# A change to a kernel

A Trainium2 kernel in raw Bass. Each change is traced through the code before it is run; then its result is given, and at the end why.

## The inputs

From the reference program:

~~~python
kernel_name = 'mk_flamingo_gated_d4_seqx_r8_2cd954'
~~~

The reference program's inputs, by name, type and shape:

~~~text
x: float32 [32, 64, 256]
ctx_2048: float32 [32, 64, 256]
mask_BxS2_bk0: bool [32, 64]
g_xattn: float32 [4]
g_ffn: float32 [4]
L0_ffn_gate_w: float32 [8, 256]
L0_ffn_w1: float32 [8, 256, 176]
L0_ffn_w3: float32 [8, 256, 176]
L0_ffn_w2: float32 [8, 176, 256]
L0_ffn_sw1: float32 [256, 352]
L0_ffn_sw3: float32 [256, 352]
L0_ffn_sw2: float32 [352, 256]
L1_xattn_Wq: float32 [256, 256]
L1_xattn_Wg: float32 [256, 256]
L1_xattn_bg: float32 [256]
L1_xattn_Wkv: float32 [512, 256]
L1_xattn_Wo: float32 [256, 256]
L1_ffn_router_w: float32 [8, 256]
L1_ffn_gate_w: float32 [8, 512, 256]
L1_ffn_up_w: float32 [8, 512, 256]
L1_ffn_down_w: float32 [8, 256, 512]
L2_xattn_Wq: float32 [256, 256]
L2_xattn_Wk: float32 [64, 256]
L2_xattn_Wv: float32 [64, 256]
L2_xattn_Wfc: float32 [256, 256]
L2_xattn_bfc: float32 [256]
L2_ffn_W1: float32 [7, 256, 256]
L2_ffn_Wg: float32 [7, 256, 256]
L2_ffn_W2: float32 [7, 256, 256]
L2_ffn_Ws1: float32 [256, 256]
L2_ffn_Wsg: float32 [256, 256]
L2_ffn_Ws2: float32 [256, 256]
L2_ffn_gate_w: float32 [256, 7]
L2_ffn_gate_b: float32 [7]
L2_ffn_biases: float32 [7]
L3_xattn_decay: float32 []
L3_xattn_W_in: float32 [256, 256]
L3_xattn_b_in: float32 [256]
L3_xattn_W_out: float32 [256, 256]
L3_xattn_b_out: float32 [256]
L3_xattn_gamma: float32 [256]
L3_xattn_beta: float32 [256]
L3_ffn_w1: float32 [1024, 256]
L3_ffn_w2: float32 [256, 1024]
~~~

## The kernel

This version passes the check below. Parts that the changes do not touch are left out, as marked.

~~~python
from contextlib import ExitStack
import numpy as np
import concourse.bass as bass
from concourse import mybir
ACT = mybir.ActivationFunctionType
ALU = mybir.AluOpType
AX = mybir.AxisListType
F32 = mybir.dt.float32
F32R = mybir.dt.float32r
BF16 = mybir.dt.bfloat16
F16 = mybir.dt.float16
I32 = mybir.dt.int32
# ... lines 13 to 15 left out
P = 128
D = 256
DC = D // P
BATCH, SEQ = 32, 64
TOK = BATCH * SEQ
TILES = TOK // P
BT = 4
BLK = BT * P
# ... lines 24 to 40 left out
def build_program(nc, io):
    ctx = ExitStack()
    with ctx:
        def sb(name, shape, dt=F32):
            return ctx.enter_context(nc.sbuf_tensor(name, shape, dt))
        def sem(name):
            return ctx.enter_context(nc.semaphore(name))
        def sems(prefix, names):
            return [sem(prefix + "_" + name) for name in names.split()]
        X = sb("resid", [P, TILES, D])
# ... lines 51 to 72 left out
        whi_at = nc.sbuf_base
        whi = sb("whi", [P, 2, SPLIT], F32R)
        wlo_at = nc.sbuf_base
        wlo = sb("wlo", [P, 2, SPLIT], F32R)
        ahi = sb("ahi", [P, 2, BLK], F32R)
# ... lines 78 to 84 stand in the diff
            def __init__(self):
                self.at = 0
            def __call__(self, *shape, dt=F32):
                n = int(np.prod(shape))
# ... lines 89 to 119 left out
        def hold(eng, s, value):
            eng.wait_ge(s, value)
            eng.sem_inc(passed, 1)
# ... lines 123 to 171 left out
        def make_norm(sublayer, parts=None, split=None, turn=0):
# ... lines 173 to 198 left out
            def vector_tile(dve, t, k, into):
# ... lines 200 to 204 left out
                dve.tensor_scalar(into, x_tile(t), flat(ln_mv[:, ds(t, 1), 0:1]), ln_rstd[:, ds(t, 1)],
                                  ALU.subtract, ALU.mult).then_inc(n.xn, 1)
# ... lines 207 to 209 left out
            def vector_rest(dve, i, at=0):
                for c in range(DC):
                    dve.wait_ge(n.hi, (n.first_tp + i) * DC + c + 1)
                    dve.tensor_tensor(flat(xlo[:, c:c + 1, ds(i * BLK, BLK)]), bank[at + c][:, :],
                                      flat(xhi[:, c:c + 1, ds(i * BLK, BLK)]).bitcast(F32),
                                      ALU.subtract).then_inc(n.lo, 1)
# ... lines 216 to 222 left out
            def scalar(act, i, at=0):
                for c in range(DC):
                    act.wait_ge(n.tp, (n.first_tp + i) * DC + c + 1)
                    to = flat(xhi[:, c:c + 1, ds(i * BLK, BLK)]) if parts is None else parts[:, c, :]
                    act.activation(to, bank[at + c][:, :], ACT.Copy).then_inc(n.hi, 1)
# ... lines 228 to 237 left out
        def make_scan():
# ... lines 239 to 245 left out
            def gpsimd(pool):
                pool.memset(of_row, 0.0).then_inc(scan.masks, 1)
                for h in range(2):
                    pool.wait_ge(scan.masks, 1 + h)
                    pool.affine_select(out=of_row, in_=of_row, compare_op=ALU.not_equal, fill=1.0,
                                       base=1 - SEQ * (h + 1), pattern=[[1, SEQ]], channel_multiplier=1).then_inc(scan.masks, 1)
# ... lines 252 to 283 left out
        RING = 4
        ctx_here = sems("ctx_here", "0 1 2 3")
        RING_LOADS = 16 * TILES // RING
        def inside(t):
            return not isinstance(t, int) or 0 <= t < TILES
# ... lines 289 to 292 left out
        def layer0_attention(before, done):
# ... lines 294 to 298 left out
            prob, probT = lay(2, P), lay(2, P)
            low_max, bias, total, inv, scale = lay(RING), lay(2), lay(RING), lay(2), lay(2)
# ... lines 301 to 307 left out
            SOFT, BARRED, CASTS_FROM = 2, 16e30, 6
            IN, SCORE, TURN, OUT = bank[0:2], bank[2:4], bank[4:6], bank[6:8]
            def sync(sp):
                for i in range(BLOCKS):
                    if i:
                        x_sync(sp, i)
                    sp.dma_start(context[:, i * BT:(i + 1) * BT, :], block_of(io["ctx_2048"], i)).then_inc(s.ctx[i], 16)
# ... lines 315 to 317 left out
            def gpsimd(pool):
# ... lines 319 to 322 left out
                pool.affine_select(out=flat_same, in_=flat_same, compare_op=ALU.is_equal, fill=0.0, base=0,
                                   pattern=[[0, TILES], [-1, 2], [0, SEQ]], channel_multiplier=1).then_inc(s.same, 1)
                by_half = half_of.rearrange("h (b j) -> h b j", b=2)
                pool.affine_select(out=by_half, in_=by_half, compare_op=ALU.is_equal, fill=0.0, base=0,
                                   pattern=[[-1, 2], [0, SEQ]], channel_multiplier=1).then_inc(s.same, 1)
# ... lines 328 to 330 left out
            def scalar_in(act, t, k):
# ... lines 332 to 334 left out
                act.activation(flat(inT[:, k % 2]), IN[k % 2][:, :], ACT.Copy).then_inc(s.inT, 1)
            def scalar(act):
                scalar_in(act, 0, 0)
                def step(t, k):
                    j = k % 2
                    if inside(t - 2):
# ... lines 341 to 343 left out
                        act.activation(probT[:, j, :], TURN[j][:, 0:P], ACT.Copy, scale=gates[:, 0:1]).then_inc(s.probT, 1)
                    if inside(t + 1):
                        scalar_in(act, t + 1, k + 1)
                    if inside(t):
                        act.wait_ge(s.soft, t * SOFT + SOFT)
                        if t >= 2:
                            act.wait_ge(s.probT_ps, t - 1)
                        act.activation(prob[:, j, :], SCORE[j][:, 0:P], ACT.Exp, scale=D ** -0.5, bias=bias[:, j:j + 1],
                                       accum_out=total[:, k:k + 1]).then_inc(s.exp, 1)
# ... lines 353 to 359 left out
            def vector(dve):
# ... lines 361 to 378 left out
                def step(t, k):
# ... lines 380 to 383 left out
                    if inside(t):
                        dve.wait_ge(s.score_ps, t + 1)
                        if t >= 2:
                            dve.wait_ge(s.exp, t - 1)
# ... lines 388 to 443 left out
        def make_router(name, use, lay, experts, w_rows, dram_w, dram_b=None, dram_bias=None):
# ... lines 445 to 523 left out
        def make_ternary():
            w = Names()
            E, I = 8, 512
            w.MAT = MAT = I * D // P
            HALF = MAT // 2
# ... lines 529 to 541 left out
            def half(v, i, m, h):
# ... lines 543 to 545 left out
            def sync(sp, i, matrices=range(3)):
                for m in matrices:
                    name = ("L1_ffn_gate_w", "L1_ffn_up_w", "L1_ffn_down_w")[m]
                    src = io[name][expert(i)].rearrange("(a p) k -> p a k", p=P)
                    to = raw_m[slot_of[i]][:, m, :].rearrange("p (a k) -> p a k", k=I if m == 2 else D)
# ... lines 551 to 572 left out
            def vector(dve, i, op):
                m, h, x = w.OPS[op]
                n = expert(i)
                to, src = half(w.tern[:, n], i, m, h), half(raw_m[slot_of[i]], i, m, h)
# ... lines 577 to 633 left out
        IN_RING, OUT_RING, AHEAD_IN = 7, 4, 4
        ROW = D + 2
# ... lines 636 to 651 left out
        def make_sorter(E, K, NT, EACH, use, gate, router, small, lay, p, rows, columns, biased, everywhere=False):
# ... lines 653 to 658 left out
            at_tile, pad_place, slot, pad = lay(NT), lay(NT), lay(NT), lay(NT)
# ... lines 660 to 665 left out
            prob, key = (lay(TILES, E), lay(TILES, E)) if biased else (None, logits)
# ... lines 667 to 832 left out
        PAIRS, BACK_PAIRS = TILES // 2, ((0, 1), (1, 2), (2, 4), (4, 8))
        def make_sorted_rows(name, E, K):
            g = Names()
            g.K, g.NT = K, K * TILES + E - 1
            g.sorted = nc.dram_tensor(name + "_sorted", (g.NT * P, ROW), F32, kind="Internal").ap()
            g.tokens = nc.dram_tensor(name + "_tokens", (TOK, D), F32, kind="Internal").ap()
            g.outputs = nc.dram_tensor(name + "_outputs", (K * TOK + g.NT * P, D), F32, kind="Internal").ap()
# ... lines 840 to 859 left out
        def clear_sync(sp, g):
            rows = g.sorted.rearrange("(j p) w -> p j w", p=P)
# ... lines 862 to 864 left out
        def sorted_experts(name, sublayer, split, turn, gate, before, done, g, experts, top, inner, shared_inner, router_args, at,
                           load_shared, load_routed, steps_at, beside):
            E, K, I, SI, NT = experts, top, inner, shared_inner, g.NT
# ... lines 868 to 871 left out
            NC = len(chunks)
            UNITS = BLOCKS * NC
# ... lines 874 to 919 left out
            got = over(name + "_got", work_at, -2048, [P, IN_RING, ROW])
# ... lines 921 to 988 left out
            def sync(sp):
# ... lines 990 to 1000 left out
                for t in range(TILES):
# ... lines 1002 to 1007 left out
                    rows = g.tokens[t * P:(t + 1) * P, :].unsqueeze(1).to_broadcast([P, K, D])
# ... lines 1009 to 1022 left out
                rows = g.outputs[0:K * TOK, :].rearrange("(k c q p) d -> c k p q d", k=K, q=2, p=P)
# ... lines 1024 to 1082 left out
            def scalar(act):
# ... lines 1084 to 1110 left out
                for j in range(NT + 2):
# ... lines 1112 to 1124 left out
                    if j >= 2:
# ... lines 1126 to 1129 left out
                        act.activation(y_out[:, i % OUT_RING, :], bank[6 + i % 2][:, 0:D], ACT.Copy,
                                       scale=got[:, i % IN_RING, D + 1:D + 2]).then_inc(s.out, 1)
# ... lines 1132 to 1387 left out
        def layer0_experts(before, done):
# ... lines 1389 to 1406 left out
            def lines(name):
                rows = over(name + "_lines", work_at, -2048, [P, 3, 2, ROW])
# ... lines 1409 to 1432 left out
        def layer1_attention(before, done):
            HEADS = 16
            HD = D // HEADS
            HC = P // HD
            AUG = P + HC
# ... lines 1438 to 1463 left out
            IN, KEYQ, VAL, SUM, NUM, OUT = bank[0], bank[1], bank[2], (bank[3], bank[4]), bank[5], bank[6]
# ... lines 1465 to 1548 left out
            def vector(dve):
# ... lines 1550 to 1558 left out
                def step(t, k):
# ... lines 1560 to 1582 left out
                    if inside(t - 1):
                        dve.wait_ge(s.num, t)
                        got = NUM[:, 0:DC * AUG].rearrange("p (c a) -> p c a", c=DC)
# ... lines 1586 to 1609 left out
            def tensor(pe):
# ... lines 1611 to 1623 left out
                def step(t, k):
# ... lines 1625 to 1628 left out
                    if inside(t - 1):
# ... lines 1630 to 1632 left out
                        for b in range(2):
                            rows = slice(b * SEQ, (b + 1) * SEQ)
# ... lines 1635 to 1655 left out
                    if inside(t - 1):
                        hold(pe, s.sum, t * 2)
                        for b in range(2):
                            rows = slice(b * SEQ, (b + 1) * SEQ)
# ... lines 1660 to 1682 left out
        def make_quant(use, lay, scratch, dst):
# ... lines 1684 to 1688 left out
            shifted = scratch.rearrange("p (j k d) -> p j k d", j=2, k=BT)
# ... lines 1690 to 1721 left out
        def layer1_experts(before, done):
            E, K, I = 8, 2, 512
            IC = I // P
            NT = K * TILES + E - 1
            MAT, EACH = ternary.MAT, 3 * ternary.MAT
            ROW = D // 2 + 1
            GATE, UP, DOWN = 0, 1, 2
            FIRST_ROWS, LEAD = 8, 14
            tokens = nc.dram_tensor("f1_tokens", (TOK, ROW), F32, kind="Internal").ap()
            outputs = nc.dram_tensor("f1_outputs", (K * TOK + NT * P, D), F32, kind="Internal").ap()
# ... lines 1732 to 1745 left out
            PAIRS = (NT + 1) // 2
# ... lines 1747 to 1752 left out
            got = over("f1_got", work_at, 0, [P, NT, ROW])
# ... lines 1754 to 1756 left out
            rows = [over(f"f1_rows{k}", work_at, 8448 + k * TILES * P // 2, [P, TILES, P], F16)[:, :, :] for k in range(K)]
# ... lines 1758 to 1765 left out
            shifted = over("f1_shifted", xhi_at, 4352, [P, 2, I])
# ... lines 1767 to 1845 left out
            def scalar_shift(act, j):
# ... lines 1847 to 1849 left out
                act.activation(shifted[:, j % 2, :], prod[:, j % 4, :], ACT.Copy, scale=rate[:, j:j + 1], bias=MAGIC).then_inc(s.shifted, 1)
# ... lines 1851 to 1855 left out
            def scalar_out(act, j):
                act.wait_ge(s.down, j + 1)
                act.wait_ge(s.pair, j // 2 + 1)
                if j >= OUT_RING:
                    act.wait_ge(gone[j % FLIGHT], gone_up_to(j - OUT_RING))
                act.activation(y_out[:, j % OUT_RING, :], bank[7][:, 0:D], ACT.Copy, scale=out_scale[:, j:j + 1]).then_inc(s.out, 1)
            def scalar(act):
# ... lines 1863 to 1873 left out
                for q in range(3 * E):
                    scalar_weights(act, q)
                    if q == 5:
                        act.wait_ge(router.soft, 2)
                        act.activation(sorter.ex[:, 1:K, :], sorter.ex[:, 1:K, :], ACT.Exp).then_inc(router.exp, 1)
# ... lines 1879 to 1899 left out
            def vector_rows(dve, i):
# ... lines 1901 to 1915 left out
                dve.tensor_scalar(row_out[:, i % 2, :, 0:D // 2].bitcast(BF16), rounded[:, i % 2, :, :], MAGIC, None, ALU.subtract).then_inc(p.rowed, 1)
# ... lines 1917 to 1935 left out
            def vector_tile(dve, link, j):
# ... lines 1937 to 1942 left out
                if j >= 4:
                    dve.wait_ge(s.shifted, j - 3)
# ... lines 1945 to 1948 left out
                dve.tensor_reduce(peak[:, j:j + 1], prod[:, j % 4, :], AX.X, ALU.max, apply_absolute_value=True).then_inc(s.peak, 1)
                if j % 2 or j + 1 == NT:
# ... lines 1951 to 1954 left out
                    dve.tensor_tensor(out_scale[:, two], unit[:, two], out_factor[:, two], ALU.mult).then_inc(s.pair, 1)
# ... lines 1956 to 2024 left out
            def tensor_turn(pe, j):
                pe.wait_ge(s.shifted, j + 1)
# ... lines 2027 to 2078 left out
        def layer2_attention(before, done):
            HEADS, GROUPS, HD = 32, 8, 8
            GD = GROUPS * HD
            PAIRS = HEADS // GROUPS // 2
            UNITS = BATCH * PAIRS
            QB = 4
# ... lines 2085 to 2087 left out
            PARTS = BATCH // QB
            PT = QB * SEQ // P
            SLOTS = 2 * QB
            ROUND = SLOTS * PAIRS
            SC = GROUPS * SEQ // P
            AUG = 16
            lay = Layout()
            wqT, wkT, wvT, wfT = lay(DC, 2, P), lay(DC, P), lay(DC, GD), lay(2, D)
# ... lines 2096 to 2107 stand in the diff
            s = Names()
            (
                s.fold, s.group, s.ones, s.bias, s.biased, s.ctx_ps, s.cT, s.x_ps, s.xT, s.kv_ps, s.kT,
                s.vblk, s.q_ps, s.qT, s.kblk, s.score, s.top, s.shifted, s.exp, s.probT_ps, s.probT, s.readT_ps, s.readT, s.read, s.inv, s.att, s.attT_ps,
                s.attT, s.out
            ) = late.of("fold group ones bias biased ctx_ps cT x_ps xT kv_ps kT vblk q_ps qT kblk score top "
                     "shifted exp probT_ps probT readT_ps readT read inv att attT_ps attT out")
            was = count_weights(loaded=16 * 5, turned=1, ready=2 * DC + 4)
            raw = over("a2_raw", work_at, ternary.slot_at[0], [P, 9 * D])
            raw_q, raw_f = raw[:, 0:2 * D].rearrange("p (a k) -> p a k", a=2), raw[:, 2 * D:4 * D].rearrange("p (a k) -> p a k", a=2)
# ... lines 2118 to 2124 stand in the diff
                for x in range(ROUND):
                    step(0, x)
                with eng.Fori(0, UNITS // ROUND - 2) as i:
                    for x in range(ROUND, 2 * ROUND):
                        step(i, x)
                for x in range(UNITS - ROUND, UNITS + last):
# ... lines 2131 to 2136 stand in the diff
                sp.wait_ge(whole_used.tern_signal, whole_used.tern)
                sp.dma_start(raw_q, io["L2_xattn_Wq"].rearrange("(a p) k -> p a k", p=P)).then_inc(weight.loaded, 16)
                sp.dma_start(raw_f, io["L2_xattn_Wfc"].rearrange("(a p) k -> p a k", p=P)).then_inc(weight.loaded, 16)
                sp.dma_start(raw_k[0:GD, :], io["L2_xattn_Wk"]).then_inc(weight.loaded, 16)
                sp.dma_start(raw_v[0:GD, :], io["L2_xattn_Wv"]).then_inc(weight.loaded, 16)
# ... lines 2142 to 2145 left out
            def early_vector(dve):
                dve.memset(vblk.rearrange("p b c a -> p (b c a)"), 0.0).then_inc(s.ones, 1)
                dve.wait_ge(s.ones, 1)
                for half in range(2):
                    rows = slice(half * SEQ, (half + 1) * SEQ)
                    dve.memset(vblk[rows, :, :, half * AUG + HD], 1.0).then_inc(s.ones, 1)
# ... lines 2152 to 2154 left out
            def sync(sp):
                tiles = io["ctx_2048"].rearrange("b s d -> (b s) d").rearrange("(t p) d -> t p d", p=P)
                layer2_weights.sync_first(sp)
                for i in range(1, TILES // RING):
                    for k in range(RING):
                        sp.wait_ge(s.ctx_ps, (i - 1) * (RING // PT) + k // PT + 1)
                        sp.dma_start(ctx_in[:, k, :], tiles[i * RING + k]).then_inc(ctx_here[k], 16)
# ... lines 2162 to 2168 stand in the diff
            def gpsimd(pool):
                flat_band = band.rearrange("p h g -> p (h g)")
                pool.memset(flat_band, 1.0).then_inc(s.group, 1)
                pool.wait_ge(s.group, 1)
                pool.affine_select(out=flat_band, in_=flat_band, compare_op=ALU.is_ge, fill=0.0, base=0,
                                   pattern=[[-HD, 2 * GROUPS]], channel_multiplier=1).then_inc(s.group, 1)
                pool.wait_ge(s.group, 2)
                pool.affine_select(out=flat_band, in_=flat_band, compare_op=ALU.is_ge, fill=0.0, base=HD - 1,
                                   pattern=[[HD, 2 * GROUPS]], channel_multiplier=-1).then_inc(s.group, 1)
# ... lines 2178 to 2195 stand in the diff
                    layer1_tail.combined(pool, 2 * h + 2)
                    if h == PARTS - 1:
                        pool.sem_clear(early.range)
                    norm.gpsimd_pair(pool, h)
# ... lines 2200 to 2214 left out
            def scalar_context(act, h, at):
                act.wait_ge(s.ctx_ps, h + 1)
                for c in range(DC):
                    got = IN[:, c * QB * SEQ:(c + 1) * QB * SEQ].rearrange("p (b t) -> p b t", b=QB)
                    act.activation(cT[:, c], got.unsqueeze(2).to_broadcast([P, QB, 2, SEQ]), ACT.Copy).then_inc(s.cT, 1)
# ... lines 2220 to 2223 left out
            def scalar_first_queries(act, e):
                act.wait_ge(s.q_ps, e + 1)
                act.activation(qT[:, 2 * e:2 * e + 2, :].rearrange("p b (m t) -> p m b t", m=2),
                               FIRST_QUERIES[e][:, 0:2 * P].rearrange("p (m b t) -> p m b t", m=2, b=2), ACT.Copy).then_inc(s.qT, 1)
            def scalar_tokens(act, h, at):
                act.wait_ge(s.x_ps, h + 2)
                act.activation(flat(xT), IN[:, :], ACT.Copy).then_inc(s.xT, 1)
            def scalar_keys(act, h, at):
                act.wait_ge(s.kv_ps, h + 1)
                if not isinstance(h, int) or h:
                    act.wait_ge(s.kblk, h * QB)
                act.activation(flat(kT), IN[:, 0:QB * SEQ], ACT.Copy).then_inc(s.kT, 1)
                got = IN[:, QB * SEQ:].rearrange("p (b c g d) -> p b c g d", b=QB, c=SC, g=2)
                for half in range(2):
                    rows = slice(half * SEQ, (half + 1) * SEQ)
                    act.activation(vblk[rows, at * QB:(at + 1) * QB, :, half * AUG:half * AUG + HD], got[rows, :, :, half, :], ACT.Copy).then_inc(s.vblk, 1)
            def scalar_queries(act, h, at):
                act.wait_ge(s.q_ps, h + 2)
                act.activation(qT[:, at * QB:(at + 1) * QB, :].rearrange("p b (m t) -> p m b t", m=2),
                               IN[:, :].rearrange("p (m b t) -> p m b t", m=2, b=QB), ACT.Copy).then_inc(s.qT, 1)
# ... lines 2244 to 2265 left out
            def scalar(act):
                act.wait_ge(weight.loaded, was.loaded + 16 * 5)
                for a in range(DC):
                    cols = raw_f[:, a, :].rearrange("p (g q m d) -> p m q g d", g=GROUPS, q=PAIRS, m=2)
                    for m in range(2):
                        act.activation(fold_f[:, a, m, :].rearrange("p (q g d) -> p q g d", q=PAIRS, g=GROUPS), cols[:, m], ACT.Copy).then_inc(s.fold, 1)
                act.wait_ge(weight.turned, was.turned + 1)
                for c in range(DC):
                    cols = bank[0][:, c * D:(c + 1) * D].rearrange("p (g q m d) -> p m q g d", g=GROUPS, q=PAIRS, m=2)
                    for m in range(2):
                        act.activation(wqT[:, c, m, :].rearrange("p (q g d) -> p q g d", q=PAIRS, g=GROUPS), cols[:, m], ACT.Copy).then_inc(weight.ready, 1)
                act.activation(flat(wfT), bank[1][:, :], ACT.Copy).then_inc(weight.ready, 1)
                for half in range(2):
                    act.activation(wkT[:, :, half * GD:(half + 1) * GD], bank[2][:, 0:DC * GD].rearrange("p (c k) -> p c k", c=DC), ACT.Copy).then_inc(weight.ready, 1)
                act.activation(flat(wvT), bank[2][:, DC * GD:2 * DC * GD], ACT.Copy).then_inc(weight.ready, 1)
                act.wait_ge(s.ones, 3)
                for stage in (scalar_context, scalar_keys):
                    stage(act, 0, 0)
                for stage in (scalar_first_tokens, scalar_first_queries):
                    for e in range(PT):
                        stage(act, e)
# ... lines 2287 to 2293 stand in the diff
                    if x % 4 == 0 and inside(i, x - 8, UNITS):
                        act.wait_ge(s.attT_ps, nth(i, x - 8, TILE_U) + 1)
                        act.activation(attendedT, OUT[:, 0:2 * P].rearrange("p (b m t) -> p m b t", b=2, m=2), ACT.Copy).then_inc(s.attT, 1)
                    if 1 <= x % PART <= 4 and inside(i, x + PART, UNITS):
                        scalar_stages[x % PART - 1](act, nth(i, x, PART) + 1, (x // PART + 1) % 2)
                    if x % 2 == 0 and inside(i, x - 2, UNITS):
                        act.wait_ge(s.readT_ps, nth(i, x - 2, BATCH_U) + 1)
                        act.activation(readT[:, (x - 2) // 2 % 2, :], READ[:, 0:PAIRS * P], ACT.Copy).then_inc(s.readT, 1)
# ... lines 2302 to 2306 left out
            def vector(dve):
# ... lines 2308 to 2313 left out
                layer1_tail.combine_tile(dve, UP_FRONT - 1)
                def step(i, x):
                    if x % PART == 0 and inside(i, x + PART, UNITS):
                        for e in range(PT):
# ... lines 2318 to 2343 stand in the diff
                        hold(dve, done, before[1] + t + 1)
# ... lines 2345 to 2351 stand in the diff
                    hold(pe, s.qT, h + 1)
                for e in range(PT):
                    k = at * PT + e
                    hold(pe, ctx_here[k], RING_LOADS + h * 8 - at * 8 + 16)
                for c in range(DC):
                    for e in range(PT):
                        tp = pe.transpose(IN[:, (c * PT + e) * P:(c * PT + e + 1) * P], ctx_in[:, at * PT + e, c * P:(c + 1) * P], ident[:, :])
                tp.then_inc(s.ctx_ps, 1)
            def tensor_first_tokens(pe, e):
                hold(pe, norm.xn, norm.first * BT + e + 1)
                if e == 0:
                    pe.wait_ge(s.kT, 1)
# ... lines 2364 to 2373 left out
            def tensor_tokens(pe, h, at):
                hold(pe, norm.xn, norm.first * BT + h * PT + PT)
                hold(pe, s.cT, h * DC + DC)
                for c in range(DC):
                    for e in range(PT):
                        tp = pe.transpose(IN[:, (c * PT + e) * P:(c * PT + e + 1) * P], xn[:, at * PT + e, c * P:(c + 1) * P], ident[:, :])
                tp.then_inc(s.x_ps, 1)
            def tensor_keys(pe, h, at):
                if isinstance(h, int) and h == 0:
# ... lines 2383 to 2385 left out
                for c in range(DC):
                    pe.matmul(IN[:, 0:QB * SEQ], wkT[:, c, :], cT[:, c, :, 0, :], start=c == 0, stop=c == DC - 1)
                for b in range(QB):
                    for c in range(DC):
                        to = QB * SEQ + b * GD
                        mm = pe.matmul(IN[:, to:to + GD], cT[:, c, b].rearrange("p h t -> p (h t)"), wvT[:, c, :], start=c == 0, stop=c == DC - 1)
                mm.then_inc(s.kv_ps, 1)
            def tensor_queries(pe, h, at):
                hold(pe, s.vblk, h * 2 + 2)
                for m in range(2):
                    for c in range(DC):
                        mm = pe.matmul(IN[:, m * QB * SEQ:(m + 1) * QB * SEQ], wqT[:, c, m, :], xT[:, c, :], start=c == 0, stop=c == DC - 1)
# ... lines 2398 to 2416 stand in the diff
                for c in range(DC):
                    for a in range(DC):
                        pe.transpose(bank[0][:, c * D + a * P:c * D + (a + 1) * P], raw_q[:, a, c * P:(c + 1) * P], ident[:, :])
                for m in range(2):
                    for a in range(DC):
                        pe.transpose(bank[1][:, m * D + a * P:m * D + (a + 1) * P], fold_f[:, a, m, :], ident[:, :])
                for j, w in enumerate((raw_k, raw_v)):
                    for c in range(DC):
                        at = (j * DC + c) * GD
                        tp = pe.transpose(bank[2][:, at:at + GD], w[0:GD, c * P:(c + 1) * P], ident[0:GD, 0:GD])
                tp.then_inc(weight.turned, 1)
                pe.wait_ge(weight.ready, was.ready + 2 * DC + 4)
                for stage in (tensor_context, tensor_keys):
                    stage(pe, 0, 0)
                for e in range(PT):
# ... lines 2432 to 2438 stand in the diff
                        B = nth(i, x - 1, BATCH_U)
                        hold(pe, s.probT, i * ROUND + x)
                        if pair == 0 and (not isinstance(B, int) or B):
                            hold(pe, s.readT, B)
                        for c in range(SC):
                            mm = pe.matmul(READ[c * 2 * AUG:(c + 1) * 2 * AUG, pair * P:(pair + 1) * P], vblk[:, slot, c, :],
                                           probT[:, (x - 1) % 2, c * P:(c + 1) * P], start=True, stop=True, skip_group_check=True)
                        if pair == PAIRS - 1:
                            mm.then_inc(s.readT_ps, 1)
                    if inside(i, x, UNITS):
                        hold(pe, s.exp, i * ROUND + x + 1)
# ... lines 2450 to 2457 stand in the diff
                        if not isinstance(t, int) or t:
                            hold(pe, done, before[1] + t)
                        for j in range(2):
                            for m in range(PAIRS):
                                at = (j * PAIRS + m) * P
                                tp = pe.transpose(OUT[:, at:at + P], readT[:, j, m * P:(m + 1) * P], ident[:, :])
                        tp.then_inc(s.read, 1)
                    if x % 4 == 3 and inside(i, x - 7, UNITS):
                        hold(pe, s.att, nth(i, x - 7, TILE_U) + 1)
                        for j in range(2):
                            tp = pe.transpose(OUT[:, j * P:(j + 1) * P], attended[:, j], ident[:, :])
                        tp.then_inc(s.attT_ps, 1)
                    if x % 4 == 0 and inside(i, x - 8, UNITS):
                        hold(pe, s.attT, nth(i, x - 8, TILE_U) + 1)
                        for m in range(2):
                            mm = pe.matmul(OUT[:, 2 * P:2 * P + D], attendedT[:, m].rearrange("p b t -> p (b t)"), wfT[:, m, :], start=m == 0, stop=m == 1)
                        mm.then_inc(s.out, 1)
                    if x in ENTRY_TURNS:
# ... lines 2476 to 2481 stand in the diff
            E, K, I = 7, 3, 256
            IC = I // P
            NT = K * TILES + E - 1
            UP_COLS, DOWN_AT = 2 * I, DC * 2 * I
            EACH = DOWN_AT + IC * D
            UNITS = BLOCKS * IC
# ... lines 2488 to 2490 left out
            GATHERS = 8
            GATE = gates[:, 6:7]
            tokens = nc.dram_tensor("f2_tokens", (TOK, D), F32, kind="Internal").ap()
            outputs = nc.dram_tensor("f2_outputs", (K * TOK + NT * P, D), F32, kind="Internal").ap()
# ... lines 2495 to 2523 left out
            got = over("f2_got", work_at, 9504, [P, GATHERS, D])
            hot_at = L2_WEIGHTS + 2 * E * EACH
            rows = [over(f"f2_rows{k}", base, at, [P, TILES, P], F16)[:, :, :] for k, (base, at) in enumerate(((xn_at, 0), (ctx_sb_at, 0), (work_at, 9504)))]
# ... lines 2527 to 2560 left out
            def gpsimd_weights(pool, e):
# ... lines 2562 to 2568 left out
                for h in range(PIECES):
                    here, there = slice(e * EACH + h * PIECE, e * EACH + (h + 1) * PIECE), slice(h * PIECE, (h + 1) * PIECE)
                    pool.wait_ge(p.hi, e * PIECES + h + 1)
                    pool.tensor_tensor(rlo[:, here], staging[:, e % STAGES, there], rhi[:, here].bitcast(F32), ALU.subtract).then_inc(p.lo, 1)
# ... lines 2573 to 2648 left out
            GROUPS = (slice(0, 2 * BT), slice(2 * BT, 3 * BT), slice(3 * BT, TILES))
# ... lines 2650 to 2686 left out
            def entry_low(dve, i, c):
                dve.wait_ge(norm.hi, (norm.first_tp + i) * DC + c + 1)
                dve.tensor_tensor(flat(xlo[:, c:c + 1, ds(i * BLK, BLK)]), ENTRY[i][c][:, :],
                                  flat(xhi[:, c:c + 1, ds(i * BLK, BLK)]).bitcast(F32), ALU.subtract).then_inc(norm.lo, 1)
# ... lines 2691 to 2693 left out
            def entry_shared_low(pool):
                pool.wait_ge(p.hi0, 1)
                pool.tensor_tensor(slo[:, :], raw_s[:, 0:DOWN_AT], shi[:, :].bitcast(F32), ALU.subtract).then_inc(p.lo0, 1)
# ... lines 2697 to 2744 left out
            def scalar(act):
# ... lines 2746 to 2759 left out
                act.wait_ge(router.soft, 3)
                act.activation(sorter.prob, sorter.logits, ACT.Exp).then_inc(router.exp, 1)
# ... lines 2762 to 2967 left out
        def make_whole_weights():
            w = Names()
            I = 1024
            IC = I // P
            MAT = I * D // P
# ... lines 2973 to 3024 left out
            def tensor_turn(pe):
                for q in range(4):
                    m, half = divmod(q, 2)
# ... lines 3028 to 3032 left out
            def scalar_keep(act):
                for q in range(4):
                    act.wait_ge(whole.w_tp, was.w_tp + q + 1)
                    to = w.up[:, q, :] if q < 2 else flat(w.down[:, q % 2 * IC // 2:(q % 2 + 1) * IC // 2, :])
# ... lines 3037 to 3171 left out
        def layer3_experts(before, done):
            I = 1024
            IC = I // P
            HALF = I // 2
# ... lines 3176 to 3182 left out
            hidden, shifted, wholeT = lay(2, I), lay(2, I), lay(2, I, dt=BF16)
# ... lines 3184 to 3215 left out
            def scalar_gelu(act, T, k):
                act.wait_ge(s.up, was.up + T + 1)
                act.wait_ge(s.shifted, was.shifted + T - 1)
                for h in range(2):
                    act.activation(hidden[:, k % 2, h * HALF:(h + 1) * HALF], bank[2 * (k % 2) + h][:, :], ACT.Gelu,
                                   scale=gelu_scale[:, ds(T, 1)]).then_inc(s.relu, 1)
# ... lines 3222 to 3268 left out
            def scalar(act):
# ... lines 3270 to 3279 left out
                def step(i, more):
                    for k in range(BT):
                        T = i * BT + k
# ... lines 3283 to 3286 left out
            def vector(dve):
# ... lines 3288 to 3297 left out
                def step(i, more):
                    for k in range(BT):
                        T = i * BT + k
# ... lines 3301 to 3311 left out
            def tensor(pe):
# ... lines 3313 to 3319 left out
                def step(i, more):
                    for k in range(BT):
                        T = i * BT + k
# ... lines 3323 to 3389 left out
~~~

## The check

Each version is built for the chip and then run in the instruction-level simulator with its race detector on. The run must end, and the outputs must be finite and agree with the reference within bounds. A version can fail by a data race, a semaphore race, a deadlock, NaN or inf, wrong values, a read of memory that it has not written, or a refusal by the build. The simulator fills memory that was never written with NaN and refuses most reads of bytes that still belong to an earlier tile. The race detector takes semaphore waits and drains, with what follows from them, as order. Queue order serves between TensorE's matmuls and transposes, except in the row-tile case below; on another engine it does not order a compute instruction's write after an earlier compute instruction's read, whatever the distance. It also counts as data races, when nothing orders them, two engines on one PSUM bank and 32-partition quadrant, reads included; two matmuls from different row tiles of one tiling mode into one bank and quadrant; and two Pool instructions in which different Q7 cores both read or both write the same 16 partitions, the cores being counted from each operand's start partition. A wait on an engine's compute instruction covers its earlier compute instructions. Most reads of SBUF or PSUM bytes last written under another tensor's name are refused, padding included.

## Change 1, to the kernel above

~~~diff
--- before.py
+++ after.py
@@ -78,7 +78,8 @@
         alo = sb("alo", [P, 2, BLK], F32R)
         route_hi = sb("route_hi", [P, DC, P], F32R)
         route_lo = sb("route_lo", [P, DC, P], F32R)
-        bank = [ctx.enter_context(nc.psum_tensor(f"bank{i}", [P, 512], F32)) for i in range(8)]
+        bank_pair = [ctx.enter_context(nc.psum_tensor(f"bank{2 * i}{2 * i + 1}", [P, 2, 512], F32)) for i in range(4)]
+        bank = [bank_pair[i // 2][:, i % 2, :] for i in range(8)]
         def over(name, base, at, shape, dt=F32):
             return nc.alloc_sbuf_tensor_at(name, shape, dt, offset=base + 4 * at)
         class Layout:
@@ -2096,12 +2097,14 @@
             xT, cT = lay(DC, QB * SEQ), lay(DC, QB, 2, SEQ)
             qT = lay(SLOTS, 2 * SEQ)
             kT = lay(QB, SEQ)
-            kblk = lay(QB, GROUPS, SEQ)
+            HALVES, HALF = 2, GROUPS // 2
+            kblk = lay(QB, HALF, SEQ)
             vblk = lay(SLOTS, SC, 2 * AUG)
-            score, prob, probT = lay(2, GROUPS * SEQ), lay(2, GROUPS * SEQ), lay(2, GROUPS * SEQ)
+            SCORES = 2 * PAIRS
+            score, prob, probT = lay(SCORES, GROUPS * SEQ), lay(2, GROUPS * SEQ), lay(2, GROUPS * SEQ)
             top, inv = lay(2, GROUPS), lay(2 * PAIRS, GROUPS)
             attended, attendedT = lay(2, PAIRS * GD), lay(2, 2, SEQ)
-            band, in_group = lay(2, GROUPS), lay(GROUPS)
+            band, in_group, in_half = lay(2, GROUPS), lay(GROUPS), lay(HALF)
             readT = lay(2, PAIRS * P)
             bias = lay(D)
             norm = make_norm(4)
@@ -2118,7 +2121,7 @@
             raw_k, raw_v = raw[:, 4 * D:5 * D], raw[:, 5 * D:6 * D]
             fold_f = raw[:, 6 * D:8 * D].rearrange("p (a m k) -> p a m k", a=DC, m=2)
             raw_b = raw[:, 8 * D:9 * D]
-            SOFT, IN, TURN, READ, OUT = (bank[0], bank[1], bank[4], bank[6]), bank[2], bank[3], bank[5], bank[7]
+            SOFT, IN, TURN, READ, OUT = (bank_pair[0], bank_pair[2]), bank[2], bank[3], bank[6], bank[7]
             def inside(i, x, units):
                 return not isinstance(i, int) or 0 <= x < units
             def over_units(eng, step, last):
@@ -2131,6 +2134,9 @@
                     step(0, x)
             def nth(i, x, per):
                 return i * (ROUND // per) + x // per
+            def soft(x):
+                at = x // PAIRS % 2 * HALF * SEQ
+                return SOFT[x % PAIRS][:, :, at:at + HALF * SEQ]
             PART = QB * PAIRS
             BATCH_U, TILE_U = PAIRS, 2 * PAIRS
             def early_sync(sp):
@@ -2162,7 +2168,7 @@
                 layer2_weights.sync_late(sp)
                 for x in range(2):
                     layer2_entry.tokens(sp, x)
-                sp.wait_ge(s.score, UNITS // PAIRS)
+                sp.wait_ge(s.score, UNITS // TILE_U)
                 layer2_entry.sync(sp)
                 layer2_entry.tokens(sp, 2)
                 sp.wait_ge(norm.rstd, norm.all_there)
@@ -2178,18 +2184,20 @@
                 pool.wait_ge(s.group, 3)
                 pool.tensor_tensor(in_group, band[:, 0, :], band[:, 1, :], ALU.add).then_inc(s.group, 1)
                 pool.wait_ge(s.group, 4)
+                pool.tensor_tensor(in_half, in_group[:, 0:HALF], in_group[:, HALF:GROUPS], ALU.add).then_inc(s.group, 1)
+                pool.wait_ge(s.group, 5)
                 def biased(h):
                     for e in range(PT):
                         t = h * PT + e
                         pool.wait_ge(norm.xn, norm.first * BT + t + 1)
                         pool.tensor_tensor(x_tile(t), x_tile(t), bias, ALU.add).then_inc(s.biased, 1)
                 def keys(h):
-                    n = [P, GROUPS, SEQ]
+                    n = [P, HALF, SEQ]
                     for b in range(QB):
                         pool.wait_ge(s.kT, h + 1)
                         if not isinstance(h, int) or h:
-                            pool.wait_ge(s.score, h * QB + b - QB + 1)
-                        pool.tensor_tensor(kblk[:, b], kT[:, b, :].unsqueeze(1).to_broadcast(n), in_group.unsqueeze(2).to_broadcast(n),
+                            pool.wait_ge(s.score, (h * QB + b - QB) // 2 + 1)
+                        pool.tensor_tensor(kblk[:, b], kT[:, b, :].unsqueeze(1).to_broadcast(n), in_half.unsqueeze(2).to_broadcast(n),
                                            ALU.mult).then_inc(s.kblk, 1)
                 pool.wait_ge(*before)
                 def deviations(h):
@@ -2287,7 +2295,7 @@
                 def step(i, x):
                     if inside(i, x, UNITS):
                         act.wait_ge(s.shifted, i * ROUND + x + 1)
-                        act.activation(prob[:, x % 2, :], score[:, x % 2, :], ACT.Exp, scale=HD ** -0.5).then_inc(s.exp, 1)
+                        act.activation(prob[:, x % 2, :], score[:, x % SCORES, :], ACT.Exp, scale=HD ** -0.5).then_inc(s.exp, 1)
                     if inside(i, x - 1, UNITS):
                         act.wait_ge(s.probT_ps, i * ROUND + x)
                         act.activation(probT[:, (x - 1) % 2, :], TURN[:, :], ACT.Copy).then_inc(s.probT, 1)
@@ -2318,26 +2326,26 @@
                             vector_norm(dve, (nth(i, x, PART) + 1) * PT + e, (x // PART + 1) % 2 * PT + e)
                     if inside(i, x, UNITS):
                         U = i * ROUND + x
-                        got = SOFT[x % 4][:, :].rearrange("p (g k) -> p g k", g=GROUPS)
-                        dve.wait_ge(s.score, nth(i, x, BATCH_U) + 1)
-                        dve.tensor_reduce(top[:, x % 2, :], got, AX.X, ALU.max).then_inc(s.top, 1)
+                        got = soft(x).rearrange("p h (g k) -> p h g k", g=HALF)
+                        dve.wait_ge(s.score, nth(i, x, TILE_U) + 1)
+                        dve.tensor_reduce(top[:, x % 2, :].rearrange("p (h g) -> p h g", h=HALVES), got, AX.X, ALU.max).then_inc(s.top, 1)
                         dve.wait_ge(s.top, U + 1)
-                        if not isinstance(i, int) or x >= 2:
-                            dve.wait_ge(s.exp, U - 1)
-                        dve.tensor_tensor(score[:, x % 2, :].rearrange("p (g k) -> p g k", g=GROUPS), got,
-                                          top[:, x % 2, :].unsqueeze(2).to_broadcast([P, GROUPS, SEQ]), ALU.subtract).then_inc(s.shifted, 1)
+                        if not isinstance(i, int) or x >= SCORES:
+                            dve.wait_ge(s.exp, U - SCORES + 1)
+                        dve.tensor_tensor(score[:, x % SCORES, :].rearrange("p (h g k) -> p h g k", h=HALVES, g=HALF), got,
+                                          top[:, x % 2, :].rearrange("p (h g) -> p h g", h=HALVES).unsqueeze(3).to_broadcast([P, HALVES, HALF, SEQ]), ALU.subtract).then_inc(s.shifted, 1)
                         if x % 3 == 1 and UP_FRONT + x // 3 < TILES:
                             layer1_tail.combine_tile(dve, UP_FRONT + x // 3)
-                    if x % 4 == 0 and inside(i, x - 8, UNITS):
-                        t = nth(i, x - 8, TILE_U)
+                    if x % 4 == 1 and inside(i, x - 9, UNITS):
+                        t = nth(i, x - 9, TILE_U)
                         got = OUT[:, :].rearrange("p (m g a) -> p m g a", m=2 * PAIRS, g=GROUPS)
                         hold(dve, s.read, t + 1)
                         dve.reciprocal(inv, got[:, :, :, HD]).then_inc(s.inv, 1)
                         dve.wait_ge(s.inv, t + 1)
                         dve.tensor_tensor(attended.rearrange("p b (m g d) -> p (b m) g d", m=PAIRS, g=GROUPS), got[:, :, :, 0:HD],
                                           inv.unsqueeze(3).to_broadcast([P, 2 * PAIRS, GROUPS, HD]), ALU.mult).then_inc(s.att, 1)
-                    if x % 4 == 2 and inside(i, x - 10, UNITS):
-                        t = nth(i, x - 10, TILE_U)
+                    if x % 4 == 3 and inside(i, x - 11, UNITS):
+                        t = nth(i, x - 11, TILE_U)
                         dve.wait_ge(s.out, t + 1)
                         dve.wait_ge(s.biased, t + 1)
                         dve.scalar_tensor_tensor(x_tile(t), OUT[:, 2 * P:2 * P + D], gates[:, 2:3], x_tile(t), ALU.mult, ALU.add).then_inc(done, 1)
@@ -2345,7 +2353,7 @@
                         next_stat(dve, t)
                     if x >= ENTRY_FROM:
                         vector_entry(dve, x)
-                for x in range(UNITS + 10):
+                for x in range(UNITS + 11):
                     step(0, x)
             def tensor_context(pe, h, at):
                 if not isinstance(h, int) or h:
@@ -2398,19 +2406,21 @@
                 mm.then_inc(s.q_ps, 1)
             tensor_stages = (tensor_context, tensor_tokens, tensor_keys, tensor_queries)
             def tensor_scores(pe, i, x):
-                slot = x // PAIRS % SLOTS
                 if isinstance(i, int) and x < PART:
-                    if x % TILE_U == 0:
-                        hold(pe, s.qT, x // TILE_U + 1)
+                    hold(pe, s.qT, x // TILE_U + 1)
                 elif x % PART == 0:
                     hold(pe, s.qT, nth(i, x, PART) + 2)
-                hold(pe, s.kblk, nth(i, x, BATCH_U) + 1)
-                if not isinstance(i, int) or x >= 4:
-                    hold(pe, s.shifted, i * ROUND + x - 2)
-                for pair in range(PAIRS):
-                    rows = slice(pair * GD, (pair + 1) * GD)
-                    mm = pe.matmul(SOFT[x % 4 + pair][:, :], qT[rows, slot, :], kblk[rows, slot % QB].rearrange("p g k -> p (g k)"),
-                                   start=True, stop=True)
+                hold(pe, s.kblk, nth(i, x, BATCH_U) + 2)
+                if not isinstance(i, int) or x >= TILE_U:
+                    hold(pe, s.shifted, i * ROUND + x)
+                for b in range(2):
+                    slot = (x // PAIRS + b) % SLOTS
+                    for pair in range(PAIRS):
+                        for half in range(HALVES):
+                            at = pair * GD + half * HALF * HD
+                            rows = slice(at, at + HALF * HD)
+                            mm = pe.matmul(soft(2 * b + pair)[:, half, :], qT[rows, slot, :], kblk[rows, slot % QB].rearrange("p g k -> p (g k)"),
+                                           start=True, stop=True, skip_group_check=True)
                 mm.then_inc(s.score, 1)
             def tensor(pe):
                 pe.wait_ge(s.fold, 2 * DC)
@@ -2432,7 +2442,8 @@
                     tensor_first_tokens(pe, e)
                 for e in range(PT):
                     tensor_first_queries(pe, e)
-                    tensor_scores(pe, 0, 2 * e)
+                    if e == 0:
+                        tensor_scores(pe, 0, 0)
                 def step(i, x):
                     if inside(i, x - 1, UNITS):
                         slot, pair = (x - 1) // PAIRS % SLOTS, (x - 1) % PAIRS
@@ -2450,8 +2461,6 @@
                         for c in range(SC):
                             tp = pe.transpose(TURN[:, c * P:(c + 1) * P], prob[:, x % 2, c * P:(c + 1) * P], ident[:, :])
                         tp.then_inc(s.probT_ps, 1)
-                    if x % 2 == 1 and inside(i, x + 3, UNITS):
-                        tensor_scores(pe, i, x + 3)
                     if x % 4 == 1 and inside(i, x - 5, UNITS):
                         t = nth(i, x - 5, TILE_U)
                         hold(pe, s.readT, 2 * nth(i, x - 5, TILE_U) + 2)
@@ -2476,6 +2485,8 @@
                         layer2_entry.tensor(pe, *ENTRY_TURNS[x])
                     if x % PART < 4 and inside(i, x + PART, UNITS):
                         tensor_stages[x % PART](pe, nth(i, x, PART) + 1, (x // PART + 1) % 2)
+                    if x % TILE_U == 1 and inside(i, x + 3, UNITS):
+                        tensor_scores(pe, i, x + 3)
                 over_units(pe, step, 10)
             return sync, gpsimd, scalar, vector, tensor
         def layer2_experts(before, done):
~~~

### Trace

1. Hunks in order.
 - Eight bank tensors become four [P,2,512] tensors; `bank[i]` becomes a slice of them.
 - `kblk` halves and `score` becomes four slots deep; `in_half` is new.
 - `SOFT` takes banks 0,1,4,5 and `READ` takes bank 6. `soft(x)` is added.
 - The sync wait on `s.score` becomes `UNITS // TILE_U`.
 - Pool builds `in_half`, then a half-width `kblk`.
 - Exp reads `score[:, x % SCORES]`.
 - Vector reduces and subtracts across two banks, and its `att` and `out` steps move by one.
 - The vector range becomes `UNITS + 11`.
 - `tensor_scores` covers four units in eight K=32 matmuls, issued once per four steps.

2. Do the bank slices keep addresses? `bank_pair[i // 2][:, i % 2, :]` puts bank i at the same 2 KiB, since each tensor spans two whole banks. `bank[0:2]` still works on the list, and `[:, :]` on a [P,512] view is plain slicing.

3. Space: PAIRS = 32//8//2 = 2, so SCORES = 4. `kblk` goes 4·8·64 = 2048 to 1024 words and `score` goes 1024 to 2048. `in_half` adds 4 words. The total grows 16 bytes. `vblk` starts 1024 words lower, and `early_vector` clears it early. What occupied those bytes in layer 1, and the layout base, are left out; this stays open.

4. Is the arithmetic right? Partition p holds group (p mod 64)//8. `in_half[p, j]` is `in_group[p, j] + in_group[p, 4+j]`, so it is one at j = group mod 4. Rows `pair*64 + half*32` to +31 hold groups 4·half to 4·half+3, so output column (j,k) is group 4·half+j. The reduce view "p h (g k)" writes `top` as (h g), the old group order. The subtract writes `score` as (h g k), giving 512 columns in the old order. `in_half` is written before `pool.wait_ge(s.group, 5)`, and `kblk` reads it after.

5. Row tiles. Output `soft(2*b + pair)[:, half, :]` has column offset b·256. The map is:
 - pair 0: half 0 bank 0 (row 0), half 1 bank 1 (row 32).
 - pair 1: half 0 bank 4 (row 64), half 1 bank 5 (row 96).
 Each bank sees one row tile. The PSUM page of the Trainium skill makes different row tiles in one bank the hazard, and none occurs. For b=1, `start=True` clears bits but not the b=0 data, and neither b accumulates. Each output is 256 columns inside one bank.

6. SOFT reuse. At x=4, issued in step 1, the hold is `s.shifted` ≥ 4, so units 0-3 are read. At i=1, x=32 (from step 29), the hold is 16+32 = 48, all units before 48. The last issue is step 57, x=60, hold 60. Step 61 gives 64, and `inside` rejects it in the unrolled tail. Vector reads unit U after `s.score` ≥ U//4+1; increments total 16, matching the sync wait. PE cannot write a bank pair while Vector reads it, because both halves and both b columns are covered by that same hold.

7. `kblk` and `qT`. PE holds kblk ≥ x/2+2: x=0 gives 2, x=4 gives 4, x=8 gives 6. Pool for h=1 waits on score: b=0,1 give 1, b=2,3 give 2. Slots 0,1 were last read by tile 0 and slots 2,3 by tile 1, so this is exact. qT: x=0 needs 1, x=4 needs 2, x=8 needs 3; the first queries supply 2 and each later part one. Slots are (x//2+b)%8: x=0 uses 0,1 and x=4 uses 2,3.

8. Vector's own buffers. `score[:, x % 4]` was read by exp U−4; the wait is exp ≥ U−3, which covers it. `top[:, x % 2]` was read by the subtract of U−2. Queue order does not cover that write, but `dve.wait_ge(s.top, U + 1)` in step U−1 waits on a reduce queued after it, so it is covered. Step 4 of this trace gave three free dimensions per operand; the existing `attended` tensor_tensor has the same rank. Only one input is read from PSUM, so the VectorE PSUM rule is kept.

9. Deadlock? PE step 4t+3 holds `s.att` for tile t−1, which Vector makes in step 4t+5. That needs scores of unit 4t+5, issued in PE step 4t+1, and exp through unit 4t+1. PE step 4t+5 holds `done` for tile t−1, made in Vector step 4t+7. Its unit 4t+7 also belongs to the tile issued at 4t+1; the subtract needs exp ≥ 4t+4, whose transposes are not behind the hold. `s.out` for tile t−1 comes from PE step 4t+4. The scores for 4t+8 then need shifted ≥ 4t+8, also Vector step 4t+7. No cycle. Pool's `kblk` 4h+2 at PE step 8h−3 needs score 2h, issued at step 8h−7.

10. OUT. Vector's `att` read at 4t+9 has `s.read` from PE step 4t+5; attT at 4t+7 holds `s.att` before writing OUT. The last `out` is x=71, inside `range(UNITS + 11)`. `vector_entry(dve, 74)` is an extra call whose body is left out.

11. READ on bank 6. Writes hold `s.readT`, reads follow `s.readT_ps`. Nothing else printed in this layer names bank 6. Column tiles with K=128 share the row tile.

12. Start-up. `tensor_scores(pe, 0, 0)` now fills banks 4 and 5 before `tensor_first_queries(pe, 1)`. Which banks `FIRST_QUERIES[1]` and the late entry turns use is left out. Banks 0 and 1 were emptied before the wait on `weight.ready`. In the tail, exp ≥ 64 at step 63 implies every SOFT read is over.

13. Weighing. The printed lines show no fault. The riskiest new access is the four-bank overwrite by one score tile, closed by `hold(pe, s.shifted, i * ROUND + x)`, with the row tiles kept in separate banks by `soft(...)[:, half, :]`. The remaining risks are hidden: bank choice at start-up and entry, the moved `vblk`, and the extra entry step. A data race would be the likeliest failure; the forecast is a pass.

Verdict before the run: it passes the check (chance of passing: 71 in 100).

### Result

The version passed the check. It also gave the right result on a Trainium2 chip.

## Why change 1 passed

A near version failed with a data race:

~~~text
PsumBankConflict: PSUM bank conflict (core 0): PE WRITE(bank0) and the earlier PE WRITE(bank0) both use PSUM bank 0, partitions 0-31, and nothing orders them: the earlier instruction is PE instruction #2495 and engine PE is only synchronized with PE instructions through #2494. PSUM collision: two Tensor Engine matmuls from different row tiles (stationary operands at SBUF partitions 0 and 32, tiling mode 32x128) write the same PSUM bank quadrant (partitions 0-127 and 0-127) without ordering. The PE array runs different row tiles of one tiling mode concurrently; on trn2 this is NRT error 1004 (PSUM_COLLISION) at 4 or more fp32 columns per matmul and silently wrong sums at 1-2 columns.
[cut]
~~~

From that version to this one:

~~~diff
--- before.py
+++ after.py
@@ -79,5 +79,6 @@
         route_hi = sb("route_hi", [P, DC, P], F32R)
         route_lo = sb("route_lo", [P, DC, P], F32R)
-        bank = [ctx.enter_context(nc.psum_tensor(f"bank{i}", [P, 512], F32)) for i in range(8)]
+        bank_pair = [ctx.enter_context(nc.psum_tensor(f"bank{2 * i}{2 * i + 1}", [P, 2, 512], F32)) for i in range(4)]
+        bank = [bank_pair[i // 2][:, i % 2, :] for i in range(8)]
         def over(name, base, at, shape, dt=F32):
             return nc.alloc_sbuf_tensor_at(name, shape, dt, offset=base + 4 * at)
@@ -2121,5 +2122,5 @@
             fold_f = raw[:, 6 * D:8 * D].rearrange("p (a m k) -> p a m k", a=DC, m=2)
             raw_b = raw[:, 8 * D:9 * D]
-            SOFT, IN, TURN, READ, OUT = (bank[0], bank[1], bank[4], bank[6]), bank[2], bank[3], bank[5], bank[7]
+            SOFT, IN, TURN, READ, OUT = (bank_pair[0], bank_pair[2]), bank[2], bank[3], bank[6], bank[7]
             def inside(i, x, units):
                 return not isinstance(i, int) or 0 <= x < units
@@ -2134,4 +2135,7 @@
             def nth(i, x, per):
                 return i * (ROUND // per) + x // per
+            def soft(x):
+                at = x // PAIRS % 2 * HALF * SEQ
+                return SOFT[x % PAIRS][:, :, at:at + HALF * SEQ]
             PART = QB * PAIRS
             BATCH_U, TILE_U = PAIRS, 2 * PAIRS
@@ -2323,12 +2327,12 @@
                     if inside(i, x, UNITS):
                         U = i * ROUND + x
-                        got = SOFT[x % 4][:, :].rearrange("p (g k) -> p g k", g=GROUPS)
+                        got = soft(x).rearrange("p h (g k) -> p h g k", g=HALF)
                         dve.wait_ge(s.score, nth(i, x, TILE_U) + 1)
-                        dve.tensor_reduce(top[:, x % 2, :], got, AX.X, ALU.max).then_inc(s.top, 1)
+                        dve.tensor_reduce(top[:, x % 2, :].rearrange("p (h g) -> p h g", h=HALVES), got, AX.X, ALU.max).then_inc(s.top, 1)
                         dve.wait_ge(s.top, U + 1)
                         if not isinstance(i, int) or x >= SCORES:
                             dve.wait_ge(s.exp, U - SCORES + 1)
-                        dve.tensor_tensor(score[:, x % SCORES, :].rearrange("p (g k) -> p g k", g=GROUPS), got,
-                                          top[:, x % 2, :].unsqueeze(2).to_broadcast([P, GROUPS, SEQ]), ALU.subtract).then_inc(s.shifted, 1)
+                        dve.tensor_tensor(score[:, x % SCORES, :].rearrange("p (h g k) -> p h g k", h=HALVES, g=HALF), got,
+                                          top[:, x % 2, :].rearrange("p (h g) -> p h g", h=HALVES).unsqueeze(3).to_broadcast([P, HALVES, HALF, SEQ]), ALU.subtract).then_inc(s.shifted, 1)
                         if x % 3 == 1 and UP_FRONT + x // 3 < TILES:
                             layer1_tail.combine_tile(dve, UP_FRONT + x // 3)
@@ -2410,13 +2414,12 @@
                 if not isinstance(i, int) or x >= TILE_U:
                     hold(pe, s.shifted, i * ROUND + x)
-                for swapped, order in ((0, (0, 1)), (1, (1, 0))):
+                for b in range(2):
+                    slot = (x // PAIRS + b) % SLOTS
                     for pair in range(PAIRS):
-                        for half in order:
-                            b = half ^ swapped
-                            slot = (x // PAIRS + b) % SLOTS
-                            at, to = pair * GD + half * HALF * HD, half * HALF * SEQ
+                        for half in range(HALVES):
+                            at = pair * GD + half * HALF * HD
                             rows = slice(at, at + HALF * HD)
-                            mm = pe.matmul(SOFT[b * PAIRS + pair][:, to:to + HALF * SEQ], qT[rows, slot, :],
-                                           kblk[rows, slot % QB].rearrange("p g k -> p (g k)"), start=True, stop=True, skip_group_check=True)
+                            mm = pe.matmul(soft(2 * b + pair)[:, half, :], qT[rows, slot, :], kblk[rows, slot % QB].rearrange("p g k -> p (g k)"),
+                                           start=True, stop=True, skip_group_check=True)
                 mm.then_inc(s.score, 1)
             def tensor(pe):
~~~

The likeliest break is one bank taking K=32 matmuls from two row tiles. Each unit now needs keys from two 32-row strips of `qT` and `kblk`. The line that keeps them apart is `soft(2 * b + pair)[:, half, :]`, with `SOFT` being `(bank_pair[0], bank_pair[2])`. Pair 0 sends row tile 0 to bank 0 and row tile 32 to bank 1; pair 1 sends 64 to bank 4 and 96 to bank 5. `b` only moves the columns by 256, so each bank sees one row tile, and TensorE queue order serves within it.

The near version wrote `SOFT[b * PAIRS + pair][:, to:to + HALF * SEQ]`, so both halves of a unit shared a bank. For b=0, pair 0, half 0 and half 1 start at partitions 0 and 32 and both write bank 0, as the message says. Its swapped order put three matmuls between them, which orders nothing; that this is the named pair is likely. The deciding rule stands in the message and in the Trainium skill's PSUM page: different row tiles of one tiling mode may not write one bank and quadrant at once, disjoint columns included.

Reuse of the banks is closed by `hold(pe, s.shifted, i * ROUND + x)`: x=4 waits for 4, x=60 for 60. Vector's view spans both banks and keeps the old group order.

The trace in hindsight. The forecast was right. Step 5 decided it by mapping the four row tiles to banks 0, 1, 4 and 5; step 6 closed the reuse.

Step 9 is false in "Pool's `kblk` 4h+2 at PE step 8h−3 needs score 2h, issued at step 8h−7". That count is reached at b=1, whose wait is (4h+1−4)//2+1 = 2h−1, issued at step 8h−11; score 2h is for b=2 and 3. The absence of a cycle stands.

Steps 3, 10 and 12 rested on left-out lines: the bytes under the moved `vblk`, the extra `vector_entry` call, and the banks of `FIRST_QUERIES` and the entry turns. The pass shows no fault from them in this version.

To carry over. When a matmul's contraction is split into 32-row strips, list the start partition and the output bank of every matmul and check that each bank and quadrant takes only one row tile of one tiling mode, unless a wait or an explicit drain stands between them; other matmuls in between or disjoint columns are not an order.
